# A change to a kernel

A Trainium2 kernel in Tile for eight cores. Each change is traced through the code before it is run; then its result is given, and at the end why.

## The inputs

From the reference program:

~~~python
kernel_name = 'mk_decoder_preln_d1_seqx_r4_2f26c4'
~~~

The reference program's inputs, by name, type and shape, before any split over the cores:

~~~text
x: bfloat16 [1, 2048, 256]
ctx_1024: bfloat16 [1, 1601, 256]
L0_attn_W_qkv: bfloat16 [256, 768]
L0_attn_b_qkv: bfloat16 [768]
L0_attn_ln_w: bfloat16 [256]
L0_attn_ln_b: bfloat16 [256]
L0_xattn_Wq: bfloat16 [256, 256]
L0_xattn_bq: bfloat16 [256]
L0_xattn_Wk: bfloat16 [256, 256]
L0_xattn_bk: bfloat16 [256]
L0_xattn_Wv: bfloat16 [256, 256]
L0_xattn_bv: bfloat16 [256]
L0_xattn_Wo: bfloat16 [256, 256]
L0_xattn_bo: bfloat16 [256]
L0_ffn_Wq: bfloat16 [256, 256]
L0_ffn_bq: bfloat16 [256]
L0_ffn_Wk: bfloat16 [256, 256]
L0_ffn_bk: bfloat16 [256]
L0_ffn_Wv: bfloat16 [256, 256]
L0_ffn_bv: bfloat16 [256]
L0_ffn_Wo: bfloat16 [256, 256]
L0_ffn_bo: bfloat16 [256]
L0_ffn_router_w: bfloat16 [256, 1]
L0_ffn_router_b: bfloat16 [1]
L0_ffn_W1: bfloat16 [4, 256, 1024]
L0_ffn_b1: bfloat16 [4, 1024]
L0_ffn_W2: bfloat16 [4, 1024, 256]
L0_ffn_b2: bfloat16 [4, 256]
L0_ffn_ln1_g: bfloat16 [256]
L0_ffn_ln1_b: bfloat16 [256]
L0_ffn_ln2_g: bfloat16 [256]
L0_ffn_ln2_b: bfloat16 [256]
~~~

## The kernel

This version passes the check below.

~~~python
from contextlib import ExitStack
import ml_dtypes
import numpy as np
import concourse.bass as bass
from concourse import mybir
from concourse.expressions import smin
BF = mybir.dt.bfloat16
F32 = mybir.dt.float32
I32 = mybir.dt.int32
A = mybir.AluOpType
AX = mybir.AxisListType
AF = mybir.ActivationFunctionType
ET = mybir.EngineType
GROUP = [list(range(8))]
EPS = 1e-5
KV = 4 * 128 + 16 * 17
def input_shard_spec():
    return {}
class Background:
    HOLD = -1
    def __init__(self):
        self.tasks = []
        self.now = 0
        self.held = None
    def add(self, gen, first=False):
        self.tasks.insert(0 if first else len(self.tasks), [gen, self.now])
    def one(self, force=False):
        for t in [self.held] if self.held else list(self.tasks):
            while force or t[1] <= self.now:
                try:
                    d = next(t[0])
                except StopIteration:
                    self.tasks.remove(t)
                    break
                self.held = t if d == self.HOLD else None
                t[1] = self.now + max(d or 0, 0)
                return True
        return False
    def tick(self):
        self.now += 1
    def drain(self):
        while self.tasks:
            if not self.one():
                self.tick()
class CountPE:
    def __init__(self, eng):
        self.eng = eng
        self.cols = [0]
        self.ns = [0]
    def matmul(self, out, lhsT, rhs, **kw):
        n = int(np.prod(rhs.shape[1:]))
        self.cols[0] += n * lhsT.shape[0] // 128
        self.ns[0] += n / 1.95 + (0 if lhsT.shape[0] == 128 else 150)
        return self.eng.matmul(out, lhsT, rhs, **kw)
    def transpose(self, out, in_, ident):
        self.ns[0] += 66
        return self.eng.transpose(out, in_, ident)
def kernel(tc, ins, outs):
    nc = tc.nc
    out = outs[0][:, :, :]
    w = {k: v[tuple(slice(None) for _ in v.shape)] for k, v in ins.items()}
    V, S, G, T = nc.vector, nc.scalar, nc.gpsimd, CountPE(nc.tensor)
    def const_bf(name, arr):
        return nc.inline_tensor(np.ascontiguousarray(arr.astype(ml_dtypes.bfloat16)), name=name)
    ident_d = const_bf("c_ident", np.eye(128, dtype=np.float32))
    pp, cc_ = np.arange(128)[:, None], np.arange(192)[None]
    mB = ((cc_ - pp >= 0) & (cc_ - pp < 64)) / 128.0
    mask_d = const_bf("c_mask", mB)
    mA = np.zeros((8, 64, 64))
    mA[1:] = ((np.arange(64)[None] - np.arange(64)[:, None] + 64) < 64) / 128.0
    maskh_d = const_bf("c_maskh", mA.reshape(512, 64))
    okrow = np.ones((8, 128), np.float32)
    okrow[4, :63] = 0
    okrow_d = nc.inline_tensor(okrow, name="c_okrow")
    with ExitStack() as es:
        cst = es.enter_context(tc.sbuf_pool(name="cst", bufs=1))
        wk = es.enter_context(tc.sbuf_pool(name="wk", bufs=2))
        tmp = es.enter_context(tc.sbuf_pool(name="tmp", bufs=4))
        ptp = es.enter_context(tc.sbuf_pool(name="ptp", bufs=4))
        def C(name, shape, dt=BF):
            return cst.tile(shape, dt, name=name)
        prelude = ExitStack()
        prelude.enter_context(tc.manual_schedule(engines={ET.PE, ET.Activation, ET.DVE, ET.Pool}))
        pre = prelude.enter_context(tc.psum_pool(name="pre", bufs=8))
        def early(shape=(128, 512), dt=F32):
            return pre.tile(list(shape), dt, name="p")
        def big():
            return pss.tile([128, 3, 512], F32, name="s")
        def misc(shape=(128, 512), dt=F32):
            return (post[0].tile(list(shape), dt, name="p") if post else psm.tile(list(shape), dt, name="m"))
        post = []
        pid = nc.sync.partition_id()
        zz = C("zz", [128, 512])
        V.memset(zz[:], 0.0)
        ident = C("ident", [128, 128])
        nc.scalar.dma_start(out=ident[:], in_=ident_d[:])
        Wqkv = C("Wqkv", [128, 2, 768])
        nc.scalar.dma_start(out=Wqkv[:, 0], in_=w["L0_attn_W_qkv"][0:128, :])
        S.preload_act_table(AF.Exp)
        xo = C("xo", [128, 2, 256])
        xh = C("xh", [64, 256])
        nc.sync.dma_start(out=xo[:], in_=w["x"][0, bass.ds(pid * 256, 256), :].rearrange("(t p) c -> p t c", p=128))
        nc.sync.dma_start(out=Wqkv[:, 1], in_=w["L0_attn_W_qkv"][128:256, :])
        nc.sync.dma_start(out=xh[:], in_=w["x"][0, bass.ds((pid * 256 + 1984) % 2048, 64), :])
        ctx = C("ctx", [128, 2, 256])
        nc.sync.dma_start(out=ctx[:, 0], in_=w["ctx_1024"][0, bass.ds(pid * 128, 128), :])
        nc.sync.dma_start(out=ctx[:, 1], in_=w["ctx_1024"][0, bass.ds(smin(pid * 128 + 1024, 1473), 128), :])
        Wx = C("Wx", [128, 4, 2, 256])
        def loadw(eng, dst, n):
            eng.dma_start(out=dst, in_=w[n].rearrange("(c p) o -> p c o", p=128))
        loadw(nc.scalar, Wx[:, 1], "L0_xattn_Wk")
        loadw(nc.scalar, Wx[:, 2], "L0_xattn_Wv")
        waug = C("waug", [2, 768])
        nc.sync.dma_start(out=waug[1:2], in_=w["L0_attn_b_qkv"].rearrange("(o c) -> o c", o=1))
        maskh = C("maskh", [64, 64])
        nc.sync.dma_start(out=maskh[:], in_=maskh_d[bass.ds(pid * 64, 64), :])
        okv = C("okv", [128, 1], F32)
        nc.sync.dma_start(out=okv[:], in_=okrow_d[bass.ds(pid, 1), :].rearrange("o p -> p o"))
        brow = C("brow", [16, 128])
        frow = C("frow", [64, 128])
        V.memset(brow[:], 0.0)
        for i, n in enumerate(["L0_xattn_bq", "L0_xattn_bk", "L0_ffn_bq", "L0_ffn_bk"]):
            nc.gpsimd.dma_start(
                out=brow[4 * i : 4 * i + 4].rearrange("g (j d) -> g j d", d=32)[:, :, 0:16],
                in_=w[n].rearrange("(g j d) -> g j d", j=4, d=16),
            )
        mask = C("mask", [128, 192])
        nc.sync.dma_start(out=mask[:], in_=mask_d[:])
        loadw(nc.sync, Wx[:, 0], "L0_xattn_Wq")
        nc.sync.dma_start(out=frow[0:32], in_=w["L0_ffn_b1"].rearrange("e (f p) -> (e f) p", p=128))
        nc.sync.dma_start(out=frow[32:34], in_=w["L0_xattn_bv"].rearrange("(c p) -> c p", p=128))
        nc.sync.dma_start(out=frow[34:36], in_=w["L0_ffn_bv"].rearrange("(c p) -> c p", p=128))
        bc = {}
        def load_bc(eng, n):
            bc[n] = C("bc_" + n, [128, 256])
            eng.dma_start(out=bc[n][:], in_=w[n].partition_broadcast(128))
        load_bc(nc.sync, "L0_attn_ln_b")
        load_bc(nc.sync, "L0_attn_ln_w")
        loadw(nc.sync, Wx[:, 3], "L0_xattn_Wo")
        Wf = C("Wf", [128, 4, 2, 256])
        for i, n in enumerate(["Wq", "Wk", "Wv", "Wo"]):
            loadw(nc.sync, Wf[:, i], "L0_ffn_" + n)
        bo = C("bo", [1, 2, 256])
        nc.sync.dma_start(out=bo[:, 0], in_=w["L0_xattn_bo"].rearrange("(o c) -> o c", o=1))
        nc.sync.dma_start(out=bo[:, 1], in_=w["L0_ffn_bo"].rearrange("(o c) -> o c", o=1))
        b2 = C("b2", [1, 4, 256])
        cb = C("cb", [128, 4, 256])
        V.memset(cb[:], 0.0)
        for n in ["L0_ffn_ln1_g", "L0_ffn_ln1_b", "L0_ffn_ln2_g", "L0_ffn_ln2_b"]:
            load_bc(nc.sync, n)
        rw = C("rw", [128, 256])
        nc.sync.dma_start(out=rw[:], in_=w["L0_ffn_router_w"].rearrange("c o -> (c o)").partition_broadcast(128))
        rb = C("rb", [128, 1])
        nc.sync.dma_start(out=rb[:], in_=w["L0_ffn_router_b"].partition_broadcast(128))
        nc.sync.dma_start(out=b2[:], in_=w["L0_ffn_b2"].rearrange("(o e) c -> o e c", o=1))
        W1 = C("W1", [128, 4, 2, 1024])
        W2 = C("W2", [128, 4, 8, 256])
        onesc = C("onesc", [128, 1])
        V.memset(onesc[:], 1.0)
        mhalf = C("mhalf", [128, 4], F32)
        G.memset(mhalf[:], -0.5)
        phalf = C("phalf", [128, 4], F32)
        G.memset(phalf[:], 0.5)
        wxq = C("wxq", [128, 2, 512])
        wxk = C("wxk", [128, 2, 512])
        wfq = C("wfq", [128, 2, 512])
        wfk = C("wfk", [128, 2, 512])
        V.memset(wxq[:], 0.0)
        V.memset(wxk[:], 0.0)
        kvx = C("kvx", [128, 16, KV])
        kvf = C("kvf", [128, 16, KV])
        mine = C("mine", [128, 4, KV])
        for i in (0, 2, 3):
            V.memset(mine[:, i, 512:KV].rearrange("p (h d) -> p h d", d=17)[:, :, 16:17], 1.0)
        ones2 = C("ones2", [128, 128])
        ob = C("ob", [128, 2, 256])
        QZ = C("QZ", [128, 2, 4, 4, 128])
        for t_ in (wfq, wfk, ob, ones2):
            V.memset(t_[:], 0.0)
        V.memset(ones2[0:1], 1.0)
        V.memset(ones2[32:33], 1.0)
        def powr(dst, src, n, half):
            G.tensor_tensor(dst, src, half[0 : dst.shape[0], 0:n], A.pow)
        def stats(xin, nm, extra_var=None):
            st = wk.tile([128, 6], F32, name="st" + nm)
            V.bn_stats(st[:], xin)
            mv = wk.tile([128, 2], F32, name="mv" + nm)
            V.bn_aggr(mv[:], st[:])
            ve = wk.tile([128, 1], F32, name="ve" + nm)
            if extra_var is None:
                V.tensor_scalar_add(ve[:], mv[:, 1:2], EPS)
            else:
                V.scalar_tensor_tensor(ve[:], extra_var, EPS, mv[:, 1:2], A.mult, A.add)
            rs = wk.tile([128, 1], F32, name="rs" + nm)
            powr(rs[:], ve[:], 1, mhalf)
            return mv[:, 0:1], rs[:]
        def layernorm(xin, dst, nm):
            m, r = stats(xin, nm)
            V.tensor_scalar(dst, xin, m, r, A.subtract, A.mult)
        def affine_ln(xin, dst, nm, gamma, resid, extra_var=None):
            m, r = stats(xin, nm, extra_var)
            d_ = tmp.tile([128, 256], F32, name="aln", tag="tmp")
            V.scalar_tensor_tensor(d_[:], xin, m, gamma, A.subtract, A.mult)
            V.scalar_tensor_tensor(dst, d_[:], r, resid, A.mult, A.add)
        def transpose2(src, dst, copy=None, alloc=misc):
            p = alloc((128, 2, 128), BF)
            for c in range(2):
                T.transpose(p[:, c], src[:, c * 128 : c * 128 + 128], ident[:])
            (copy or V.tensor_copy)(dst, p[:])
        spare = early()
        collective = ExitStack()
        first_kv = collective.enter_context(tc.collective(replica_groups=GROUP, shared_outs=[kvx[:]], sems=2))
        def send_kv(i):
            first_kv.remote_dma_broadcast_einops(kvx[:, 8 * i : 8 * i + 8], mine[:, i], remote_sem=first_kv.sems[i], repeat="R p f -> S p R f")
        def keep_warm(n):
            for _ in range(n):
                T.matmul(spare[:, 0:256], zz[:, 0:128], zz[:, 0:256], start=True, stop=True)
        keep_warm(17)
        xT = C("xT", [128, 2, 320])
        ptA = [early((128, 192), BF) for _ in range(2)]
        for c in range(2):
            cs = slice(c * 128, c * 128 + 128)
            T.transpose(ptA[c][:, 64:192], xo[:, 0, cs], ident[:])
            T.transpose(ptA[c][:, 0:64], xh[:, cs], ident[0:64, 0:64])
        for c in range(2):
            S.copy(xT[:, c, 0:192], ptA[c][:])
        pcs = [(early(), 0, 512), (early(), 512, 768)]
        for c in range(2):
            for p, a, b in pcs:
                T.matmul(p[0:1, 0 : b - a], onesc[:], Wqkv[:, c, a:b], start=c == 0, stop=c == 1)
        for p, a, b in pcs:
            S.mul(waug[0:1, a:b], p[0:1, 0 : b - a], -1.0)
        mv0 = C("mv0", [128, 3, 2], F32)
        V.memset(mv0[:, 0], 1.0)
        st0 = C("st0", [128, 3, 6], F32)
        ve0 = C("ve0", [128, 3], F32)
        sd0 = C("sd0", [128, 3], F32)
        rv0 = C("rv0", [128, 3], F32)
        ms = C("ms", [128, 3, 2])
        aug = C("aug", [2, 320])
        def row_std(a, b):
            V.tensor_scalar_add(ve0[:, a:b], mv0[:, a:b, 1], EPS)
            powr(sd0[:, a:b], ve0[:, a:b], b - a, phalf)
        def row_cols(a, b):
            V.tensor_copy(ms[:, a:b, 0], mv0[:, a:b, 0])
            V.reciprocal(rv0[:, a:b], ve0[:, a:b])
            V.tensor_copy(ms[:, a:b, 1], sd0[:, a:b])
        V.bn_stats(st0[:, 1], xo[:, 0])
        V.bn_stats(st0[0:64, 0], xh[:])
        V.bn_aggr(mv0[:, 1], st0[:, 1])
        V.bn_aggr(mv0[0:64, 0], st0[0:64, 0])
        row_std(0, 2)
        V.bn_stats(st0[:, 2], xo[:, 1])
        V.bn_aggr(mv0[:, 2], st0[:, 2])
        row_cols(0, 2)
        row_std(2, 3)
        woT = C("woT", [128, 2, 256])
        wvT = C("wvT", [128, 2, 256])
        def transpose_w(i, dst, pad, alloc=early, copy=None):
            p = alloc((128, 2, 256), BF)
            for ic in range(2):
                for oc in range(2):
                    T.transpose(p[:, ic, oc * 128 : oc * 128 + 128], Wx[:, i, oc, ic * 128 : ic * 128 + 128], ident[:])
            if pad:
                (copy or S.copy)(dst[:].rearrange("p c (h d) -> p c h d", d=32)[:, :, :, 0:16], p[:].rearrange("p c (h d) -> p c h d", d=16))
            else:
                (copy or S.copy)(dst[:], p[:])
        def k_fill(i, srcT, wk_, bcols, alloc, on_act):
            p = alloc()
            for g in range(4):
                for c in range(2):
                    T.matmul(p[:, g * 128 : g * 128 + 128], wk_[:, c, g * 128 : g * 128 + 128], srcT[:, c], start=c == 0, stop=c == 1)
            if on_act:
                for g in range(4):
                    gs = slice(g * 128, g * 128 + 128)
                    S.activation(mine[:, i, gs], p[:, gs], AF.Identity, bias=bcol[:, bcols + g : bcols + g + 1])
            else:
                dst = mine[:, i, 0:512].rearrange("p (g q) -> p g q", g=4)
                V.tensor_tensor(dst, p[:].rearrange("p (g q) -> p g q", g=4), bcast(bcols), A.add)
        def v_fill(i, srcT, wv_, alloc, on_act, ok=None):
            p = alloc()
            for c in range(2):
                T.matmul(p[:, 0:256], srcT[:, c], wv_[:, c], start=c == 0, stop=c == 1)
            dst = mine[:, i, 512:KV].rearrange("p (h d) -> p h d", d=17)[:, :, 0:16]
            p3 = p[:, 0:256].rearrange("p (h d) -> p h d", d=16)
            if ok is not None:
                S.activation(dst, p3, AF.Copy, scale=ok)
            elif on_act:
                S.copy(dst, p3)
            else:
                V.tensor_copy(dst, p3)
        def bcast(bcols):
            return bcol[:, bcols : bcols + 4].rearrange("p (g o) -> p g o", o=1).to_broadcast([128, 4, 128])
        stg = wk.tile([128, 1920], mybir.dt.float32r, name="stg", tag="x8")
        qT = stg[:, 0:512].rearrange("p (c t q) -> p c t q", c=2, t=2)
        kT = stg[:, 512:1152].rearrange("p (c q) -> p c q", c=2)
        v0 = stg[:, 1152:1920].rearrange("p (t c) -> p t c", t=3)
        sT = C("sT", [128, 2, 192], mybir.dt.float32r)
        TOK = ((0, 64), (64, 192), (192, 320))
        def proj_mm(dst, wof, a, b, step, first, last):
            n = b - a
            for o in range(2):
                ws = slice(wof + o * 128, wof + o * 128 + 128)
                l, r = (Wqkv[:, step, ws], xT[:, step, a:b]) if step < 2 else (waug[:, ws], aug[:, a:b])
                T.matmul(dst[:, o * n : o * n + n], l, r, start=first and o == 0, stop=last, skip_group_check=True)
        def v_mm(dst, t, steps):
            a, b = TOK[t]
            for c in steps:
                l, r = (xT[:, c, a:b], Wqkv[:, c, 512:768]) if c < 2 else (aug[:, a:b], waug[:, 512:768])
                T.matmul(dst[0 : b - a, 0:256], l, r, start=c == 0, stop=c == 2, skip_group_check=True)
        def two(p, n):
            return p[:, 0 : 2 * n].rearrange("p (o q) -> p o q", o=2)
        pqa, pka = early(), early()
        proj_mm(pqa, 0, 64, 192, 0, True, False)
        proj_mm(pka, 256, 0, 192, 0, True, False)
        proj_mm(pqa, 0, 64, 192, 1, False, False)
        proj_mm(pka, 256, 0, 192, 1, False, False)
        paug = early()
        for t in (1, 0):
            n = TOK[t][1] - TOK[t][0]
            T.matmul(paug[0:2, slice(*TOK[t])], ms[0:n, t], ident[0:n, 0:n], start=True, stop=True)
        S.copy(aug[:, 0:192], paug[0:2, 0:192])
        pva = [early(), early()]
        v_mm(pva[1], 1, (0, 1))
        proj_mm(pka, 256, 0, 192, 2, False, True)
        proj_mm(pqa, 0, 64, 192, 2, False, True)
        v_mm(pva[1], 1, (2,))
        v_mm(pva[0], 0, (0, 1, 2))
        V.tensor_copy(qT[:, :, 0], two(pqa, 128))
        S.copy(kT[:, :, 0:192], two(pka, 192))
        transpose_w(1, wxk, True)
        V.tensor_scalar(v0[:, 1], pva[1][:, 0:256], rv0[:, 1:2], None, A.mult)
        V.tensor_scalar(v0[0:64, 0], pva[0][0:64, 0:256], rv0[0:64, 0:1], None, A.mult)
        pb = early((128, 16), BF)
        T.transpose(pb[:], brow[:], ident[0:16, 0:16])
        bcol = C("bcol", [128, 16], F32)
        xb = C("xb", [128, 2, 256], F32)
        for t in range(2):
            G.tensor_tensor(xb[:, t], xo[:, t], bc["L0_attn_ln_b"][:], A.add)
        x1 = C("x1", [128, 2, 256], F32)
        psc = early()
        for c in range(2):
            T.matmul(psc[:, 0:128], kT[:, c, 64:192], qT[:, c, 0], start=c == 0, stop=c == 1)
        for c in range(2):
            T.matmul(psc[0:64, 128:192], kT[:, c, 0:64], qT[:, c, 0, 0:64], start=c == 0, stop=c == 1)
        V.tensor_tensor(sT[:, 0, 0:128], psc[:, 0:128], mask[:, 0:128], A.mult)
        V.tensor_tensor(sT[0:64, 0, 128:192], psc[0:64, 128:192], maskh[:], A.mult)
        pc = early((128, 2, 256), BF)
        for c in range(2):
            for t in range(2):
                T.transpose(pc[:, t, c * 128 : c * 128 + 128], ctx[:, t, c * 128 : c * 128 + 128], ident[:])
        cT = C("cT", [128, 2, 2, 128])
        S.copy(cT[:].rearrange("p t c q -> p t (c q)"), pc[:])
        S.copy(bcol[:], pb[:])
        transpose_w(2, wvT, False)
        po = early()[:, 0:256]
        T.matmul(po, sT[:, 0, 0:128], v0[:, 1], start=True, stop=False, skip_group_check=True)
        T.matmul(po[0:64], sT[0:64, 0, 128:192], v0[0:64, 0], start=False, stop=True, skip_group_check=True)
        k_fill(0, cT[:, 0], wxk, 4, early, True)
        v_fill(0, cT[:, 0], wvT, early, True)
        send_kv(0)
        row_cols(2, 3)
        affine_ln(po, x1[:, 0], "o", bc["L0_attn_ln_w"][:], xb[:, 0], extra_var=ve0[:, 1:2])
        h0 = wk.tile([128, 256], BF, name="h")
        layernorm(x1[:, 0], h0[:], "1")
        ptB = early((128, 2, 128), BF)
        for c in range(2):
            T.transpose(ptB[:, c], xo[:, 1, c * 128 : c * 128 + 128], ident[:])
        S.copy(xT[:, :, 192:320], ptB[:])
        paug = early()
        T.matmul(paug[0:2, 0:128], ms[:, 2], ident[:], start=True, stop=True)
        S.copy(aug[:, 192:320], paug[0:2, 0:128])
        pqb, pkb, pvb = early(), early(), early()
        for c in range(3):
            proj_mm(pqb, 0, 192, 320, c, c == 0, c == 2)
            proj_mm(pkb, 256, 192, 320, c, c == 0, c == 2)
        v_mm(pvb, 2, (0, 1, 2))
        S.copy(qT[:, :, 1], two(pqb, 128))
        S.copy(kT[:, :, 192:320], two(pkb, 128))
        S.activation(v0[:, 2], pvb[:, 0:256], AF.Copy, scale=rv0[:, 2:3])
        S.copy(mine[:, 1, 512:KV].rearrange("p (h d) -> p h d", d=17)[:, :, 16], okv[:].to_broadcast([128, 16]))
        k_fill(1, cT[:, 1], wxk, 4, early, True)
        v_fill(1, cT[:, 1], wvT, early, True, okv[:])
        waits = []
        def exchange(*pairs):
            with tc.collective(replica_groups=GROUP, shared_outs=[d for d, _ in pairs], sems=len(pairs)) as cc:
                for i, (dst, m_) in enumerate(pairs):
                    cc.remote_dma_broadcast_einops(dst, m_, remote_sem=cc.sems[i], repeat="R p f -> S p R f")
                    waits.append(lambda i=i, dst=dst, cc=cc: cc.wait_inc(cc.sems[i], 16, acquire=[dst]))
        def arrive():
            while waits:
                waits.pop(0)()
        transpose_w(0, wxq, True)
        hT = C("hT", [128, 2, 2, 128])
        QTx = C("QTx", [128, 4, 256])
        QTf = C("QTf", [128, 4, 256])
        def q_fill(src, wq, bcols, dst, t, alloc=misc):
            split = alloc is early
            parts = ((2, 3), (0, 1)) if split else ((0, 1, 2, 3),)
            for gs in parts:
                p = alloc()
                for i, g in enumerate(gs):
                    for c in range(2):
                        T.matmul(p[:, i * 128 : i * 128 + 128], wq[:, c, g * 128 : g * 128 + 128], src[:, c], start=c == 0, stop=c == 1)
                if split and gs[0] == 2:
                    for i, g in enumerate(gs):
                        S.activation(dst[:, g, t * 128 : t * 128 + 128], p[:, i * 128 : i * 128 + 128], AF.Identity, bias=bcol[:, bcols + g : bcols + g + 1])
                else:
                    n = len(gs)
                    bias = bcol[:, bcols : bcols + n].rearrange("p (g o) -> p g o", o=1).to_broadcast([128, n, 128])
                    V.tensor_tensor(dst[:, 0:n, t * 128 : t * 128 + 128], p[:, 0 : n * 128].rearrange("p (g q) -> p g q", g=n), bias, A.add)
        send_kv(1)
        psb = early()
        for c in range(2):
            T.matmul(psb[:, 0:128], kT[:, c, 192:320], qT[:, c, 1], start=c == 0, stop=c == 1)
        for c in range(2):
            T.matmul(psb[:, 128:192], kT[:, c, 64:192], qT[:, c, 1, 0:64], start=c == 0, stop=c == 1)
        keep_warm(6)
        transpose2(h0, hT[:, 0], V.tensor_copy, early)
        keep_warm(1)
        q_fill(hT[:, 0], wxq, 0, QTx, 0, early)
        V.tensor_tensor(sT[:, 1], psb[:, 0:192], mask[:], A.mult)
        V.memset(QZ[:, 0].rearrange("p b c d -> p (b c d)"), 0.0)
        keep_warm(3)
        for i in range(2):
            first_kv.wait_inc(first_kv.sems[i], 16, acquire=[kvx[:, 8 * i : 8 * i + 8]])
        collective.close()
        for c in range(2):
            G.tensor_copy(wfk[:, c].rearrange("p (h d) -> p h d", d=32)[:, :, 0:16], Wf[:, 1, c].rearrange("p (h d) -> p h d", d=16))
            G.tensor_copy(wfq[:, c].rearrange("p (h d) -> p h d", d=32)[:, :, 0:16], Wf[:, 0, c].rearrange("p (h d) -> p h d", d=16))
        for e in range(4):
            V.tensor_copy(W1[0:1, e, 0, 0:1], kvx[0:1, 12, 0:1])
            V.tensor_copy(W2[0:1, e, 0, 0:1], kvx[0:1, 12, 0:1])
        for e in range(4):
            nc.sync.dma_start(out=W1[:, e], in_=w["L0_ffn_W1"][e].rearrange("(c p) f -> p c f", p=128))
            nc.sync.dma_start(out=W2[:, e], in_=w["L0_ffn_W2"][e].rearrange("(f p) o -> p f o", p=128))
        prelude.close()
        es.enter_context(tc.manual_schedule(engines={ET.PE, ET.Activation}))
        stream = ExitStack()
        pss = stream.enter_context(tc.psum_pool(name="pss", bufs=2))
        psm = stream.enter_context(tc.psum_pool(name="psm", bufs=1))
        psa = stream.enter_context(tc.psum_pool(name="psa", bufs=1))
        def out_bias(Wo, bcols, i):
            p = misc()
            for c in range(2):
                T.matmul(p[0:1, 0:256], bvc[:, bcols + c : bcols + c + 1], Wo[:, c], start=c == 0, stop=False)
            T.matmul(p[0:1, 0:256], onesc[0:1], bo[:, i], start=False, stop=True)
            V.tensor_copy(ob[0:1, i], p[0:1, 0:256])
            V.tensor_tensor(ob[32:33, i], p[0:1, 0:256], ob[0:1, i], A.subtract)
        x2 = C("x2", [128, 2, 256], F32)
        src = C("src", [128, 2, 256], F32)
        srcT = C("srcT", [128, 2, 2, 128])
        eo = C("eo", [128, 2, 8, 257])
        bg = Background()
        b1c = C("b1c", [128, 36])
        bvc = b1c[:, 32:36]
        nb1 = C("nb1", [128, 32], F32)
        ready = set(("x", k) for k in range(13))
        HOLD = Background.HOLD
        def weights_prep():
            G.memset(QZ[:, 1].rearrange("p b c d -> p (b c d)"), 0.0)
            yield 6
            p = misc((128, 36), BF)
            T.transpose(p, frow[0:36], ident[0:36, 0:36])
            V.tensor_copy(b1c[:], p[:])
            V.tensor_scalar(nb1[:], p[:, 0:32], -1.0, None, A.mult)
            yield 1
            transpose_w(3, woT, False, misc, V.tensor_copy)
            yield 1
            out_bias(woT, 0, 0)
            yield 1
            out_bias(Wf[:, 3], 2, 1)
            yield 3
            for e in range(4):
                p = misc()
                T.matmul(p[0:1, 0:256], onesc[0:1], b2[0:1, e], start=True, stop=False)
                for f in range(8):
                    T.matmul(p[0:1, 0:256], b1c[:, e * 8 + f : e * 8 + f + 1], W2[:, e, f], start=False, stop=f == 7)
                    if f in (2, 5):
                        yield HOLD
                V.tensor_copy(cb[0:1, e], p[0:1, 0:256])
                V.tensor_tensor(cb[32:33, e], p[0:1, 0:256], cb[0:1, e], A.subtract)
                yield 1
        def stage1_b():
            yield 1
            p = misc()
            T.matmul(p[:, 0:256], sT[:, 1, 0:128], v0[:, 2], start=True, stop=False, skip_group_check=True)
            T.matmul(p[0:64, 0:256], sT[:, 1, 128:192], v0[:, 1], start=False, stop=True, skip_group_check=True)
            po1 = tmp.tile([128, 256], F32, name="po1", tag="tmp")
            V.tensor_copy(po1[:], p[:, 0:256])
            affine_ln(po1[:], x1[:, 1], "o", bc["L0_attn_ln_w"][:], xb[:, 1], extra_var=ve0[:, 2:3])
            h = wk.tile([128, 256], BF, name="h")
            layernorm(x1[:, 1], h[:], "1")
            yield 5
            transpose2(h, hT[:, 1])
            yield 1
            q_fill(hT[:, 1], wxq, 0, QTx, 1)
            ready.add("q1")
            pad_q(QTx, "x", 1)
            yield 1
        LO, HI = 1e-20, 1e20
        cnt = C("cnt", [128, 4], F32)
        def attn_norm(acc, chk=None):
            a3 = acc[:, 0:272].rearrange("p (h d) -> p h d", d=17)
            rec = wk.tile([128, 16, 1], F32, name="rec")
            V.reciprocal(rec[:], a3[:, :, 16:17])
            an = wk.tile([128, 256], BF, name="an")
            V.tensor_tensor(an[:].rearrange("p (h d) -> p h d", d=16), a3[:, :, 0:16], rec[:].to_broadcast([128, 16, 16]), A.mult)
            if chk is not None:
                ok = wk.tile([128, 16], F32, name="ok")
                V.tensor_single_scalar(ok[:], rec[:, :, 0], LO, A.is_ge)
                V.scalar_tensor_tensor(ok[:], rec[:, :, 0], HI, ok[:], A.is_le, A.mult, accum_out=cnt[:, chk : chk + 1])
                checked.add(chk)
            return an
        checked = set()
        def out_proj(aT, Wo, i):
            p = misc()
            for c in range(2):
                T.matmul(p[:, 0:256], aT[:, c], Wo[:, c], start=c == 0, stop=False)
            T.matmul(p[:, 0:256], ones2[:], ob[:, i], start=False, stop=True)
            return p[:, 0:256]
        def cross_tail(t, an):
            yield 1
            aT = wk.tile([128, 2, 128], BF, name="aT")
            transpose2(an, aT[:])
            yield 1
            p = out_proj(aT, woT, 0)
            V.tensor_tensor(x2[:, t], p, x1[:, t], A.add)
            m, r = stats(x2[:, t], "2")
            sb = wk.tile([128, 256], BF, name="sb")
            V.tensor_scalar(sb[:], x2[:, t], m, r, A.subtract, A.mult)
            yield 3
            transpose2(sb, srcT[:, t])
            V.tensor_scalar(src[:, t], x2[:, t], m, r, A.subtract, A.mult)
            yield 1
            k_fill(2 + t, srcT[:, t], wfk, 12, misc, False)
            yield
            v_fill(2 + t, srcT[:, t], Wf[:, 2], misc, False)
            exchange((kvf[:, 8 * t : 8 * t + 8], mine[:, 2 + t]))
            yield 1
            q_fill(srcT[:, t], wfq, 8, QTf, t)
            arrive()
            pad_q(QTf, "f", t)
            ready.add("f%d" % t)
            ready.update(("f", 8 * t + k) for k in range(8))
            yield
        def ffn_tail(t, an, final=False):
            yield 1
            aT = wk.tile([128, 2, 128], BF, name="aT")
            transpose2(an, aT[:])
            yield 1
            p = out_proj(aT, Wf[:, 3], 1)
            z = tmp.tile([128, 256], F32, name="z", tag="tmp")
            V.tensor_tensor(z[:], p, src[:, t], A.add)
            y = wk.tile([128, 256], F32, name="y")
            affine_ln(z[:], y[:], "3", bc["L0_ffn_ln1_g"][:], bc["L0_ffn_ln1_b"][:])
            yb = wk.tile([128, 256], BF, name="yb")
            V.tensor_copy(yb[:], y[:])
            yield 9 if post else 3
            yT = wk.tile([128, 2, 128], BF, name="yT")
            transpose2(yb, yT[:])
            yield 0 if post else 1
            hF = wk.tile([128, 4, 8, 128], BF, name="hF", tag="x8")
            items = [(e, f) for e in range(4) for f in range(8)]
            for i0 in range(0, 32, 4):
                p = misc()
                e, f0 = items[i0]
                for i in range(4):
                    for c in range(2):
                        T.matmul(p[:, i * 128 : i * 128 + 128], W1[:, e, c, (f0 + i) * 128 : (f0 + i) * 128 + 128], yT[:, c], start=c == 0, stop=c == 1)
                bias = nb1[:, i0 : i0 + 4].rearrange("p (f o) -> p f o", o=1).to_broadcast([128, 4, 128])
                V.tensor_tensor(hF[:, e, f0 : f0 + 4], p[:].rearrange("p (f q) -> p f q", f=4), bias, A.max)
                if i0 == 4:
                    ky = wk.tile([128, 1], F32, name="ky")
                    yy = tmp.tile([128, 256], F32, name="yy", tag="tmp")
                    V.scalar_tensor_tensor(yy[:], y[:], 1.0, rw[:], A.mult, A.mult, accum_out=ky[:])
                    V.tensor_tensor(ky[:], ky[:], rb[:], A.add)
                    ki = wk.tile([128, 1], I32, name="ki")
                    V.tensor_copy(ki[:], ky[:])
                    kf = wk.tile([128, 1], F32, name="kf")
                    V.tensor_copy(kf[:], ki[:])
                    gt = wk.tile([128, 1], F32, name="gt")
                    V.tensor_tensor(gt[:], kf[:], ky[:], A.is_gt)
                    V.tensor_tensor(kf[:], kf[:], gt[:], A.subtract)
                    V.tensor_copy(ki[:], kf[:])
                    V.tensor_single_scalar(ki[:], ki[:], 3, A.bitwise_and)
                    V.tensor_copy(kf[:], ki[:])
                    mk = wk.tile([128, 4], F32, name="mk")
                    for e_ in range(4):
                        V.tensor_single_scalar(mk[:, e_ : e_ + 1], kf[:], float(e_), A.is_equal)
                yield
            for e in range(4):
                p = misc()
                T.matmul(p[:, 0:256], ones2[:], cb[:, e], start=True, stop=False)
                for f in range(8):
                    T.matmul(p[:, 0:256], hF[:, e, f], W2[:, e, f], start=False, stop=f == 7)
                    if f == 3 and not post:
                        yield HOLD
                V.scalar_tensor_tensor(y[:], p[:, 0:256], mk[:, e : e + 1], y[:], A.mult, A.add)
                yield
            if t == 1 and not final:
                tot = wk.tile([128, 1], F32, name="tot")
                V.tensor_reduce(tot[:], eo[:, 0, :, 256], AX.X, A.add)
                totb = wk.tile([128, 1], BF, name="totb")
                V.tensor_copy(totb[:], tot[:])
                p = misc()
                T.matmul(p[0:1, 0:1], totb[:], onesc[:], start=True, stop=True)
                V.tensor_copy(unsafe[:], p[0:1, 0:1])
            x2b = tmp.tile([128, 256], F32, name="x2b", tag="tmp")
            V.tensor_tensor(x2b[:], x2[:, t], bc["L0_ffn_ln2_b"][:], A.add)
            o = wk.tile([128, 257], BF, name="o")
            affine_ln(y[:], o[:, 0:256], "4", bc["L0_ffn_ln2_g"][:], x2b[:])
            while len(checked) < 4:
                yield 1
            if final:
                V.memset(o[:, 256:257], 0.0)
            else:
                nok = wk.tile([128, 1], F32, name="nok")
                V.tensor_reduce(nok[:], cnt[:], AX.X, A.add)
                V.tensor_scalar(o[:, 256:257], nok[:], -1.0, 64.0, A.mult, A.add)
            exchange((eo[:, t], o[:]))
            arrive()
            nc.sync.dma_start(out=out[0].rearrange("(r t p) c -> p t r c", r=8, t=2)[:, t], in_=eo[:, t, :, 0:256])
            yield
        unsafe = C("unsafe", [1, 1], I32)
        XS = (QTx, kvx, "x")
        FS = (QTf, kvf, "f")
        segs = [
            (XS, 0, range(13), cross_tail, None),
            (XS, 1, range(13), cross_tail, None),
            (FS, 0, range(8), None, None),
            (FS, 1, range(1), None, None),
            (FS, 0, range(8, 16), ffn_tail, 2),
            (FS, 1, range(1, 16), ffn_tail, 3),
        ]
        banks = [(si, k, j) for si, g in enumerate(segs) for k in g[2] for j in range(4)]
        left = [len(g[2]) * 4 for g in segs]
        accs, kept = {}, {}
        pending = []
        bg.add(weights_prep())
        padded = set()
        def pad_q(src, nm, t):
            for j in range(4):
                r = slice(32 * j, 32 * j + 32)
                G.tensor_copy(QZ[r, t, j], src[r, :, t * 128 : t * 128 + 128])
            padded.add((nm, t))
        pad_q(QTx, "x", 0)
        bg.add(stage1_b())
        def emit_pv():
            while pending:
                si, k, j, pt, b = pending[0]
                (_, kv, _), t, _, after, start = segs[si]
                if si not in accs:
                    acc = psa.tile([128, 512], F32, name="acc")
                    if start is not None:
                        for i in range(2):
                            T.matmul(acc[:, 0:272], ident[:], kept[start][:, i], start=i == 0, stop=False, skip_group_check=True)
                    first = start is None
                    accs[si] = acc
                    open_acc[:] = [acc]
                else:
                    first = False
                acc = accs[si]
                for g in range(4):
                    h = 4 * g + j
                    T.matmul(acc[:, h * 17 : h * 17 + 17], pt[:, b, g * 128 : g * 128 + 128], kv[:, k, 512 + h * 17 : 529 + h * 17], start=first and g == 0, stop=False, skip_group_check=True)
                pending.pop(0)
                left[si] -= 1
                if left[si] == 0:
                    open_acc.clear()
                    if after is None:
                        kept[si] = C("kept%d" % si, [128, 2, 272])
                        V.tensor_copy(kept[si][:, 0], acc[:, 0:272])
                        V.tensor_tensor(kept[si][:, 1], acc[:, 0:272], kept[si][:, 0], A.subtract)
                    else:
                        bg.add(after(t, attn_norm(acc, si if si < 2 else si - 2)), True)
                    if pending:
                        break
        open_acc, since = [], {}
        T.cols[0] = 0
        prev = []
        for u in range(0, len(banks), 3):
            grp = banks[u : u + 3]
            n = len(grp)
            def blocked():
                for si, k, j in grp:
                    nm, t = segs[si][0][2], segs[si][1]
                    if (nm, k) not in ready or (nm == "f" and "f%d" % t not in ready) or (nm == "x" and t == 1 and "q1" not in ready):
                        return True
            while blocked():
                if not bg.one():
                    bg.tick()
                    if not bg.tasks:
                        raise RuntimeError("nothing left to unblock")
            s = big()
            full = T.cols[0] < 800 and all(since.get((segs[si][0][2], segs[si][1]), 0) >= 4 for si, _, _ in grp)
            for si in {x[0] for x in grp}:
                key = (segs[si][0][2], segs[si][1])
                if key in padded:
                    since[key] = since.get(key, 0) + 1
            for g in range(4):
                for b, (si, k, j) in enumerate(grp):
                    (QT, kv, _), t = segs[si][0:2]
                    r = slice(32 * j, 32 * j + 32)
                    q = QZ[:, t, j, g] if full else QT[r, g, t * 128 : t * 128 + 128]
                    kk = kv[slice(None) if full else r, k, g * 128 : g * 128 + 128]
                    T.matmul(s[:, b, g * 128 : g * 128 + 128], kk, q, start=True, stop=True)
            pt = ptp.tile([128, 3, 512], BF, name="pt")
            S.activation(pt[:, 0:n], s[:, 0:n], AF.Exp, scale=0.25)
            pending.extend(prev.pop(0) if len(prev) > 1 else [])
            emit_pv()
            T.cols[0] = T.ns[0] = 0
            bg.one()
            bg.tick()
            prev.append([(si, k, j, pt, b) for b, (si, k, j) in enumerate(grp)])
        for p_ in prev:
            pending.extend(p_)
        emit_pv()
        emit_pv()
        stream.close()
        post.append(es.enter_context(tc.psum_pool(name="post", bufs=8)))
        spare = post[0].tile([128, 512], F32, name="p")
        while bg.tasks:
            if not bg.one():
                keep_warm(2)
            bg.tick()
        def max_attention(QT, kv, t, tiles):
            acc = post[0].tile([128, 512], F32, name="p")
            for h in range(16):
                g, j = divmod(h, 4)
                r = slice(32 * j, 32 * j + 32)
                sc = []
                mx = wk.tile([128, 4], F32, name="mx")
                for i, k0 in enumerate(range(0, tiles, 4)):
                    p = post[0].tile([128, 512], F32, name="p")
                    n = min(4, tiles - k0)
                    kk = kv[r, k0 : k0 + n, g * 128 : g * 128 + 128]
                    T.matmul(p[:, 0 : n * 128], QT[r, g, t * 128 : t * 128 + 128], kk, start=True, stop=True)
                    V.tensor_reduce(mx[:, i : i + 1], p[:, 0 : n * 128], AX.X, A.max)
                    sc.append((p, k0, n))
                m = wk.tile([128, 1], F32, name="mx1")
                V.tensor_reduce(m[:], mx[:, 0 : len(sc)], AX.X, A.max)
                V.tensor_scalar(m[:], m[:], -0.25, None, A.mult)
                pe = wk.tile([128, 16, 128], BF, name="pe", tag="x8")
                pT = wk.tile([128, 16, 128], BF, name="pT", tag="x8")
                for p, k0, n in sc:
                    S.activation(pe[:, k0 : k0 + n], p[:, 0 : n * 128].rearrange("p (k q) -> p k q", q=128), AF.Exp, scale=0.25, bias=m[:])
                for k0 in range(0, tiles, 8):
                    n = min(8, tiles - k0)
                    p = post[0].tile([128, 8, 128], BF, name="p")
                    for k in range(n):
                        T.transpose(p[:, k], pe[:, k0 + k], ident[:])
                    V.tensor_copy(pT[:, k0 : k0 + n], p[:, 0:n])
                for k in range(tiles):
                    T.matmul(acc[:, h * 17 : h * 17 + 17], pT[:, k], kv[:, k, 512 + h * 17 : 529 + h * 17], start=k == 0, stop=k == tiles - 1, skip_group_check=True)
            return acc
        bad = nc.values_load(unsafe[0:1, 0:1], min_val=0, max_val=65536)
        with tc.If(bad > 0):
            for t in range(2):
                for _ in cross_tail(t, attn_norm(max_attention(QTx, kvx, t, 13))):
                    pass
            for t in range(2):
                for _ in ffn_tail(t, attn_norm(max_attention(QTf, kvf, t, 16)), True):
                    pass
~~~

## The check

Each version is built for the chip and then run in the instruction-level simulator with its race detector on. The run must end, and the outputs must be finite and agree with the reference within bounds. A version can fail by a data race, a semaphore race, a deadlock, NaN or inf, wrong values, a read of memory that it has not written, or a refusal by the build. The simulator fills memory that was never written with NaN and refuses most reads of bytes that still belong to an earlier tile. Tile gives a tile its slot at its first write; tiles of one tag take their slots in the order in which the code first writes them, while other ready work may be reordered; a deadlock over slots is found when the kernel is built. The race detector takes semaphore waits and drains, with what follows from them, as order. Queue order serves between TensorE's matmuls and transposes, except in the row-tile case below; on another engine it does not order a compute instruction's write after an earlier compute instruction's read, whatever the distance. It also counts as data races, when nothing orders them, two engines on one PSUM bank and 32-partition quadrant, reads included; two matmuls from different row tiles of one tiling mode into one bank and quadrant; and two Pool instructions in which different Q7 cores both read or both write the same 16 partitions, the cores being counted from each operand's start partition. A wait on an engine's compute instruction covers its earlier compute instructions. Most reads of SBUF or PSUM bytes last written under another tensor's name are refused, padding included.

## Change 1, to the kernel above

~~~diff
--- before.py
+++ after.py
@@ -145,7 +145,6 @@
         nc.sync.dma_start(out=bo[:, 1], in_=w["L0_ffn_bo"].rearrange("(o c) -> o c", o=1))
         b2 = C("b2", [1, 4, 256])
         cb = C("cb", [128, 4, 256])
-        V.memset(cb[:], 0.0)
         for n in ["L0_ffn_ln1_g", "L0_ffn_ln1_b", "L0_ffn_ln2_g", "L0_ffn_ln2_b"]:
             load_bc(nc.sync, n)
         rw = C("rw", [128, 256])
@@ -175,10 +174,7 @@
         ones2 = C("ones2", [128, 128])
         ob = C("ob", [128, 2, 256])
         QZ = C("QZ", [128, 2, 4, 4, 128])
-        for t_ in (wfq, wfk, ob, ones2):
-            V.memset(t_[:], 0.0)
-        V.memset(ones2[0:1], 1.0)
-        V.memset(ones2[32:33], 1.0)
+        V.memset(QZ[:, 0].rearrange("p b c d -> p (b c d)"), 0.0)
         def powr(dst, src, n, half):
             G.tensor_tensor(dst, src, half[0 : dst.shape[0], 0:n], A.pow)
         def stats(xin, nm, extra_var=None):
@@ -284,7 +280,7 @@
             dst = mine[:, i, 512:KV].rearrange("p (h d) -> p h d", d=17)[:, :, 0:16]
             p3 = p[:, 0:256].rearrange("p (h d) -> p h d", d=16)
             if ok is not None:
-                S.activation(dst, p3, AF.Copy, scale=ok)
+                V.tensor_scalar(dst, p3, ok, None, A.mult)
             elif on_act:
                 S.copy(dst, p3)
             else:
@@ -358,29 +354,14 @@
         T.matmul(po[0:64], sT[0:64, 0, 128:192], v0[0:64, 0], start=False, stop=True, skip_group_check=True)
         k_fill(0, cT[:, 0], wxk, 4, early, True)
         v_fill(0, cT[:, 0], wvT, early, True)
+        affine_ln(po, x1[:, 0], "o", bc["L0_attn_ln_w"][:], xb[:, 0], extra_var=ve0[:, 1:2])
         send_kv(0)
-        row_cols(2, 3)
-        affine_ln(po, x1[:, 0], "o", bc["L0_attn_ln_w"][:], xb[:, 0], extra_var=ve0[:, 1:2])
         h0 = wk.tile([128, 256], BF, name="h")
         layernorm(x1[:, 0], h0[:], "1")
-        ptB = early((128, 2, 128), BF)
-        for c in range(2):
-            T.transpose(ptB[:, c], xo[:, 1, c * 128 : c * 128 + 128], ident[:])
-        S.copy(xT[:, :, 192:320], ptB[:])
-        paug = early()
-        T.matmul(paug[0:2, 0:128], ms[:, 2], ident[:], start=True, stop=True)
-        S.copy(aug[:, 192:320], paug[0:2, 0:128])
-        pqb, pkb, pvb = early(), early(), early()
-        for c in range(3):
-            proj_mm(pqb, 0, 192, 320, c, c == 0, c == 2)
-            proj_mm(pkb, 256, 192, 320, c, c == 0, c == 2)
-        v_mm(pvb, 2, (0, 1, 2))
-        S.copy(qT[:, :, 1], two(pqb, 128))
-        S.copy(kT[:, :, 192:320], two(pkb, 128))
-        S.activation(v0[:, 2], pvb[:, 0:256], AF.Copy, scale=rv0[:, 2:3])
-        S.copy(mine[:, 1, 512:KV].rearrange("p (h d) -> p h d", d=17)[:, :, 16], okv[:].to_broadcast([128, 16]))
-        k_fill(1, cT[:, 1], wxk, 4, early, True)
-        v_fill(1, cT[:, 1], wvT, early, True, okv[:])
+        for t_ in (wfk, wfq, ob, ones2, cb):
+            G.memset(t_[:], 0.0)
+        G.memset(ones2[0:1], 1.0)
+        G.memset(ones2[32:33], 1.0)
         waits = []
         def exchange(*pairs):
             with tc.collective(replica_groups=GROUP, shared_outs=[d for d, _ in pairs], sems=len(pairs)) as cc:
@@ -391,6 +372,7 @@
             while waits:
                 waits.pop(0)()
         transpose_w(0, wxq, True)
+        keep_warm(10)
         hT = C("hT", [128, 2, 2, 128])
         QTx = C("QTx", [128, 4, 256])
         QTf = C("QTf", [128, 4, 256])
@@ -409,31 +391,11 @@
                     n = len(gs)
                     bias = bcol[:, bcols : bcols + n].rearrange("p (g o) -> p g o", o=1).to_broadcast([128, n, 128])
                     V.tensor_tensor(dst[:, 0:n, t * 128 : t * 128 + 128], p[:, 0 : n * 128].rearrange("p (g q) -> p g q", g=n), bias, A.add)
-        send_kv(1)
-        psb = early()
-        for c in range(2):
-            T.matmul(psb[:, 0:128], kT[:, c, 192:320], qT[:, c, 1], start=c == 0, stop=c == 1)
-        for c in range(2):
-            T.matmul(psb[:, 128:192], kT[:, c, 64:192], qT[:, c, 1, 0:64], start=c == 0, stop=c == 1)
-        keep_warm(6)
         transpose2(h0, hT[:, 0], V.tensor_copy, early)
         keep_warm(1)
         q_fill(hT[:, 0], wxq, 0, QTx, 0, early)
-        V.tensor_tensor(sT[:, 1], psb[:, 0:192], mask[:], A.mult)
-        V.memset(QZ[:, 0].rearrange("p b c d -> p (b c d)"), 0.0)
-        keep_warm(3)
-        for i in range(2):
-            first_kv.wait_inc(first_kv.sems[i], 16, acquire=[kvx[:, 8 * i : 8 * i + 8]])
-        collective.close()
-        for c in range(2):
-            G.tensor_copy(wfk[:, c].rearrange("p (h d) -> p h d", d=32)[:, :, 0:16], Wf[:, 1, c].rearrange("p (h d) -> p h d", d=16))
-            G.tensor_copy(wfq[:, c].rearrange("p (h d) -> p h d", d=32)[:, :, 0:16], Wf[:, 0, c].rearrange("p (h d) -> p h d", d=16))
-        for e in range(4):
-            V.tensor_copy(W1[0:1, e, 0, 0:1], kvx[0:1, 12, 0:1])
-            V.tensor_copy(W2[0:1, e, 0, 0:1], kvx[0:1, 12, 0:1])
-        for e in range(4):
-            nc.sync.dma_start(out=W1[:, e], in_=w["L0_ffn_W1"][e].rearrange("(c p) f -> p c f", p=128))
-            nc.sync.dma_start(out=W2[:, e], in_=w["L0_ffn_W2"][e].rearrange("(f p) o -> p f o", p=128))
+        keep_warm(4)
+        first_kv.wait_inc(first_kv.sems[0], 16, acquire=[kvx[:, 0:8]])
         prelude.close()
         es.enter_context(tc.manual_schedule(engines={ET.PE, ET.Activation}))
         stream = ExitStack()
@@ -459,7 +421,7 @@
         HOLD = Background.HOLD
         def weights_prep():
             G.memset(QZ[:, 1].rearrange("p b c d -> p (b c d)"), 0.0)
-            yield 6
+            yield 12
             p = misc((128, 36), BF)
             T.transpose(p, frow[0:36], ident[0:36, 0:36])
             V.tensor_copy(b1c[:], p[:])
@@ -470,7 +432,7 @@
             out_bias(woT, 0, 0)
             yield 1
             out_bias(Wf[:, 3], 2, 1)
-            yield 3
+            yield 5
             for e in range(4):
                 p = misc()
                 T.matmul(p[0:1, 0:256], onesc[0:1], b2[0:1, e], start=True, stop=False)
@@ -482,10 +444,53 @@
                 V.tensor_tensor(cb[32:33, e], p[0:1, 0:256], cb[0:1, e], A.subtract)
                 yield 1
         def stage1_b():
-            yield 1
+            k_fill(1, cT[:, 1], wxk, 4, misc, False)
+            row_cols(2, 3)
+            V.tensor_copy(mine[:, 1, 512:KV].rearrange("p (h d) -> p h d", d=17)[:, :, 16], okv[:].to_broadcast([128, 16]))
+            yield
+            v_fill(1, cT[:, 1], wvT, misc, False, okv[:])
+            send_kv(1)
+            yield
+            ptB = misc((128, 2, 128), BF)
+            for c in range(2):
+                T.transpose(ptB[:, c], xo[:, 1, c * 128 : c * 128 + 128], ident[:])
+            V.tensor_copy(xT[:, :, 192:320], ptB[:])
+            yield
+            first_kv.wait_inc(first_kv.sems[1], 16, acquire=[kvx[:, 8:16]])
+            collective.close()
+            paug = misc()
+            T.matmul(paug[0:2, 0:128], ms[:, 2], ident[:], start=True, stop=True)
+            V.tensor_copy(aug[:, 192:320], paug[0:2, 0:128])
+            for c in range(2):
+                G.tensor_copy(wfk[:, c].rearrange("p (h d) -> p h d", d=32)[:, :, 0:16], Wf[:, 1, c].rearrange("p (h d) -> p h d", d=16))
+                G.tensor_copy(wfq[:, c].rearrange("p (h d) -> p h d", d=32)[:, :, 0:16], Wf[:, 0, c].rearrange("p (h d) -> p h d", d=16))
+            for e in range(4):
+                V.tensor_copy(W1[0:1, e, 0, 0:1], kvx[0:1, 12, 0:1])
+                V.tensor_copy(W2[0:1, e, 0, 0:1], kvx[0:1, 12, 0:1])
+            for e in range(4):
+                nc.sync.dma_start(out=W1[:, e], in_=w["L0_ffn_W1"][e].rearrange("(c p) f -> p c f", p=128))
+                nc.sync.dma_start(out=W2[:, e], in_=w["L0_ffn_W2"][e].rearrange("(f p) o -> p f o", p=128))
+            yield
+            for wof, dst in ((256, kT[:, :, 192:320]), (0, qT[:, :, 1])):
+                p = misc()
+                for c in range(3):
+                    proj_mm(p, wof, 192, 320, c, c == 0, c == 2)
+                V.tensor_copy(dst, two(p, 128))
+                yield
+            p = misc()
+            v_mm(p, 2, (0, 1, 2))
+            V.tensor_scalar(v0[:, 2], p[:, 0:256], rv0[:, 2:3], None, A.mult)
+            yield
+            psb = misc()
+            for c in range(2):
+                T.matmul(psb[:, 0:128], kT[:, c, 192:320], qT[:, c, 1], start=c == 0, stop=c == 1)
+            for c in range(2):
+                T.matmul(psb[:, 128:192], kT[:, c, 64:192], qT[:, c, 1, 0:64], start=c == 0, stop=c == 1)
+            V.tensor_tensor(sT[:, 1], psb[:, 0:192], mask[:], A.mult)
+            yield
             p = misc()
             T.matmul(p[:, 0:256], sT[:, 1, 0:128], v0[:, 2], start=True, stop=False, skip_group_check=True)
-            T.matmul(p[0:64, 0:256], sT[:, 1, 128:192], v0[:, 1], start=False, stop=True, skip_group_check=True)
+            T.matmul(p[0:64, 0:256], sT[0:128, 1, 128:192], v0[:, 1], start=False, stop=True, skip_group_check=True)
             po1 = tmp.tile([128, 256], F32, name="po1", tag="tmp")
             V.tensor_copy(po1[:], p[:, 0:256])
             affine_ln(po1[:], x1[:, 1], "o", bc["L0_attn_ln_w"][:], xb[:, 1], extra_var=ve0[:, 2:3])
@@ -637,15 +642,15 @@
         left = [len(g[2]) * 4 for g in segs]
         accs, kept = {}, {}
         pending = []
-        bg.add(weights_prep())
         padded = set()
         def pad_q(src, nm, t):
             for j in range(4):
                 r = slice(32 * j, 32 * j + 32)
-                G.tensor_copy(QZ[r, t, j], src[r, :, t * 128 : t * 128 + 128])
+                V.tensor_copy(QZ[r, t, j], src[r, :, t * 128 : t * 128 + 128])
             padded.add((nm, t))
         pad_q(QTx, "x", 0)
         bg.add(stage1_b())
+        bg.add(weights_prep())
         def emit_pv():
             while pending:
                 si, k, j, pt, b = pending[0]
@@ -693,7 +698,7 @@
                     if not bg.tasks:
                         raise RuntimeError("nothing left to unblock")
             s = big()
-            full = T.cols[0] < 800 and all(since.get((segs[si][0][2], segs[si][1]), 0) >= 4 for si, _, _ in grp)
+            full = T.cols[0] < 800 and all(since.get((segs[si][0][2], segs[si][1]), 0) >= 2 for si, _, _ in grp)
             for si in {x[0] for x in grp}:
                 key = (segs[si][0][2], segs[si][1])
                 if key in padded:
~~~

### Trace

1. Hunks in order.
   - The V memset of `cb` goes.
   - The V memsets of `wfq, wfk, ob, ones2` go, and `QZ[:, 0]` is zeroed there instead.
   - `v_fill` with `ok` becomes a V `tensor_scalar` out of PSUM.
   - `send_kv(0)` moves below `affine_ln`. The second-half prelude work (`ptB`, `paug`, `pqb/pkb/pvb`, `mine[:, 1]`) leaves, and G memsets of `wfk, wfq, ob, ones2, cb` come in.
   - `keep_warm(10)` is added.
   - `send_kv(1)`, `psb`, the `sems[1]` wait, `collective.close()`, the `wfk/wfq` copies and the `W1/W2` loads leave the prelude. Only `sems[0]` is awaited there.
   - `weights_prep` delays change: 6 to 12, and 3 to 5.
   - `stage1_b` takes in the moved work, using `misc` (tag m, one bank).
   - `pad_q` goes from G to V, and `weights_prep` is added after `stage1_b`.
   - The `since` threshold falls from 4 to 2.

2. Memsets. `V.memset(QZ[:, 0]...)` precedes `pad_q(QTx, "x", 0)`, which is now also on V. `wfk/wfq` are zeroed on G before their padded copies on G, both from partition 0, so each Q7 core keeps its own partitions. `cb` and `ob` are zeroed before V writes their rows 0 and 32.

3. Does `G.memset(ones2[32:33], 1.0)` race with `G.memset(ones2[:], 0.0)`? Counted from start partition 32, core 0 writes what core 2 zeroed. The Trainium skill states that consecutive Pool instructions are no barrier between Q7 cores and that a wait is needed. The bytes overlap, so Tile's write-after-write tracking sees the pair and is said to generate all semaphores. Whether it emits a wait inside one engine is not shown. This stays a possible fault, not a certain one.

4. `v_fill` on V: `p3` is one PSUM input, `ok` is a [128,1] SBUF scalar and the output is SBUF. That form is legal. `k_fill(1, ..., False)` is one PSUM input plus a broadcast of `bcol`, as in the later fills.

5. Moved collective: could group 10 read `kvx[:, 8]` before `sems[1]` is awaited? Bank 32 is the first with k=8, and 32//3 = 10. `stage1_b` is stepped once per group, so its fourth step, holding `first_kv.wait_inc(first_kv.sems[1], 16, acquire=[kvx[:, 8:16]])`, is written in group 3. That comes before group 10, and the copies of `kvx[0:1, 12, 0:1]` follow the wait. The collective now outlives `prelude`; the builder's view of that is not printed.

6. `misc` with one buffer: in each step of `stage1_b` every PSUM tile is copied out by V within the same step, and the next tile's first write follows. No two tiles of tag m are needed at once, so no slot cycle appears. PSUM pools take 2*3 + 1 + 1 = 8 banks.

7. Who writes `woT` and `ob` before `cross_tail` reads them? The schedule of `Background` has to be run by hand, with m = u/3 and `now` = m (one `bg.tick()` per group). `one()` walks the task list in order and returns after one step. The list starts as [stage1_b, weights_prep].
   - m=0: `k_fill(1)`. m=1: `v_fill`, send. m=2: `ptB`. m=3: wait, `paug`, loads. Each ends in a bare `yield`, so `stage1_b` stays eligible.
   - m=4 and m=5: `kT` and `qT`. m=6: `v_mm`. m=7: `psb`.
   - m=8: `po1`, norms, `yield 5`, so it is next due at 13.
   - m=9: `weights_prep` gets its first turn: `G.memset(QZ[:, 1]...)`, then `yield 12`, so it is due at 9 + 12 = 21.
   - m=13: `transpose2`. m=14: `q_fill`, `ready.add("q1")`, `pad_q(QTx, "x", 1)`. The `QZ[:, 1]` memset at m=9 precedes it. m=15: the generator ends.
   - m=10 to 12 and m=16 to 18: nothing is due.

8. Could `blocked()` advance the background earlier? Segment 1 begins with bank 52 in group 17, and "q1" was added at m=14. All ("x", k) are in `ready` from the start. `blocked()` is therefore false through this range and adds no steps.

9. End of segment 0: 13*4 = 52 banks, the last being bank 51 in group 51//3 = 17. `prev` holds groups m-2 and m-1 when popped, so group 17 reaches `emit_pv` at m=19. There `left[0]` becomes 0 and `bg.add(after(...), True)` puts `cross_tail(0)` at index 0, due at 19. The list is [cross_tail, weights_prep].
   - m=19: `cross_tail` hits its first `yield 1`, due 20.
   - m=20: `transpose2(an, aT[:])`, `yield 1`, due 21.
   - m=21: both tasks are due at 21. `cross_tail` is first in the list, so `p = out_proj(aT, woT, 0)` is written now, and `one()` returns.
   - m=22: `weights_prep` resumes and only makes `b1c` and `nb1`, then `yield 1`. m=23: `transpose_w(3, woT, False, misc, V.tensor_copy)`.

10. That places the read `T.matmul(p[:, 0:256], aT[:, c], Wo[:, c], ...)` on `woT` two groups ahead of its only writer. `woT = C("woT", [128, 2, 256])` is a fresh tile, and no memset or DMA touches it. PE follows code order under `manual_schedule`, and a dependency on a write that comes later in the code cannot hold the read back. In the old version `yield 6` from m=0 resumed at 6, so `woT` was written near m=7, well before 21. The bias row `ob[:, 0]` would also be all zeros at this read, since `out_bias(woT, 0, 0)` comes still later.

11. Remaining places. `cb` and `W2` are used by `weights_prep` after m=23, after the m=3 loads. The `since` threshold of 2 only lets `full` begin sooner; `padded` still gates the count, and `QZ[:, 0]` is fully zeroed and padded before the loop. `sT[0:128, 1, 128:192]` is the same region as before.

12. Ranking: the `ones2` pair on Pool is possible but rests on an unseen builder choice. The read of `woT` at m=21 before its first write at m=23 is fixed by the Python order, so it holds on every schedule and on every core. The forecast is a failure as a read of never-written memory; NaN in `x2` would be its consequence if the read were let through.

Verdict before the run: it reads memory that it has not written, or goes out of bounds (chance of passing: 4 in 100).

### Result

The version read memory that it had not written, or went out of bounds.

~~~text
concourse.bass_interp.WorkerFailure: Worker process crashed during simulation: 2 (exit code 1), 3 (exit code 1), 4 (exit code 1), 5 (exit code 1), 6 (exit code 1), 7 (exit code 1), 8 (exit code 1)
Worker 2 raised RuntimeError: Attempt to read data for sbuf tensor woT_261 (id: 54) accessed memory that's uninitialized
(The other workers' errors are in this exception's `raised`, and on stderr.)
~~~

## Trying a fix

Steps 9 and 10 found this fault: the message's `woT_261` is the tile that `out_proj(aT, woT, 0)` reads at m=21, before `transpose_w(3, woT, ...)`. Queuing `weights_prep` second set it off. Swapping the two `bg.add` lines keeps `yield 12` and also mends `ob[:, 0]`.

~~~diff
--- before.py
+++ after.py
@@ -650,6 +650,6 @@
             padded.add((nm, t))
         pad_q(QTx, "x", 0)
+        bg.add(weights_prep())
         bg.add(stage1_b())
-        bg.add(weights_prep())
         def emit_pv():
             while pending:
~~~

`weights_prep` first runs at m=0 and resumes at 12, writing `woT` at 13 and `ob[:, 0]` at 14, ahead of the read at 21. `stage1_b` starts at m=1 and `weights_prep`, first in the list, takes the turns at 14 and 15, so `q_fill` falls to 17, where `blocked()` steps it before group 17 needs "q1"; the `sems[1]` wait at m=4 still precedes group 10. A hidden race around the Pool memsets of `ones2` remains the main risk, though the passing version also overlaps Pool writes on `QZ[:, 1]` from different start partitions. Chance of passing: 84 in 100.

The patched version passed the check.

The pass bears out that `woT` is now written before the read at 21; for `ob[:, 0]`, which was zeroed beforehand, the order rests on the recount of the groups. The patched version was not run on a chip. The patch cures the fault. It gives up one line of the change, the new task order, and lets `stage1_b` finish "q1" only at 17, from `blocked()`. Keeping that order and shortening `yield 12`, to `yield 1` for instance, is another place to mend.

## Why change 1 failed

The rule comes from the code and the message: PE takes its instructions in code order here, and a dependency on a write that comes later in the code cannot hold a read back, so a tile's writer has to be emitted before its reader. Before the change, `weights_prep` at the front of the list with `yield 6` ensured that. A chip would be harmed: the Trainium skill has matmuls run in program order, so `out_proj` would multiply leftover bytes, with a zero bias row.

The trace in hindsight. The forecast was right, and the cause too. Steps 9 and 10 decided it, and the recount gives the same groups.

Step 3 rested on builder behaviour not shown: whether the two overlapping Pool memsets of `ones2`, from start partitions 0 and 32, get a wait. The patched version keeps those lines and passed the race detector, so the doubt closes for the check. The chip was not run. Step 5's open point, the collective outliving `prelude`, also stands in the patched version and was accepted.

To carry over. When background generators are reordered or their yields lengthened, run the scheduler by hand to the step where a consumer, such as one inserted at the head of the list, first reads each tile, and check that the write it needs was emitted before that read.
